# A change to a kernel

A Trainium2 kernel in Tile for eight cores. Each change is traced through the code before it is run; then its result is given, and at the end why.

## The inputs

From the reference program:

~~~python
kernel_name = 'mk_adaln_d1_jaxref_r8_0d9c51'
~~~

The reference program's inputs, by name, type and shape, before any split over the cores:

~~~text
L0_attn_x: bfloat16 [2, 1024, 256]
L0_attn_Wq: bfloat16 [256, 256]
L0_attn_bq: bfloat16 [256]
L0_attn_Wk: bfloat16 [256, 256]
L0_attn_bk: bfloat16 [256]
L0_attn_Wv: bfloat16 [256, 256]
L0_attn_bv: bfloat16 [256]
L0_attn_Wo: bfloat16 [256, 256]
L0_attn_bo: bfloat16 [256]
L0_ffn_gate_w: bfloat16 [32, 256]
L0_ffn_w1: bfloat16 [32, 256, 176]
L0_ffn_w2: bfloat16 [32, 176, 256]
L0_ffn_w3: bfloat16 [32, 256, 176]
L0_ffn_sw1: bfloat16 [256, 352]
L0_ffn_sw2: bfloat16 [352, 256]
L0_ffn_sw3: bfloat16 [256, 352]
L0_c: bfloat16 [2, 256]
L0_wmod: bfloat16 [256, 1536]
~~~

## The kernel

This version passes the check below. Parts that the changes do not touch are left out, as marked.

~~~python
import numpy as np
import concourse.bass as bass
import concourse.tile as tile
from concourse import mybir
import ml_dtypes
BF = mybir.dt.bfloat16
F32 = mybir.dt.float32
ACTF = mybir.ActivationFunctionType
ALU = mybir.AluOpType
AX = mybir.AxisListType
GROUPS = [list(range(8))]
NE = 32
NI = 176
CAP = 256.0
TINY = float(np.finfo(np.float32).tiny)
def input_shard_spec():
    ax = ("core_a", "core_b", "hbm")
    return {
        "L0_attn_x": (None, ax, None),
        "L0_attn_Wq": (None, ax),
        "L0_attn_Wk": (None, ax),
        "L0_attn_Wv": (None, ax),
        "L0_attn_bq": (ax,),
        "L0_attn_bk": (ax,),
        "L0_ffn_w1": (ax, None, None),
        "L0_ffn_w3": (ax, None, None),
    }
# ... lines 28 to 57 left out
    ident = np.eye(128, dtype=np.float32)
    neg = -30000.0
    mkk = np.tril(np.full((128, 128), neg, np.float32), -1)
# ... lines 61 to 69 left out
def kernel(tc, ins, outs):
# ... lines 71 to 80 left out
    with ExitStack() as st:
        sb = st.enter_context(tc.sbuf_pool(name="sb", bufs=1))
        wk = st.enter_context(tc.sbuf_pool(name="wk", bufs=2))
        ps = st.enter_context(tc.psum_pool(name="ps", bufs=1))
        BANK = 2048
        def scores_tile(name):
            return ps.tile([128, 1024], F32, name=name, tag="S", bufs=2, offset=0)
        def hidden_tile(name):
            return ps.tile([128, 1024], F32, name=name, tag="hh", bufs=3, offset=0)
        def bank(name, tag, k, bufs=1, dt=F32):
            return ps.tile([128, 512 if dt == F32 else 1024], dt, name=name, tag=tag, bufs=bufs, offset=k * BANK)
        def coll(dst, src, **kw):
            with tc.collective(replica_groups=GROUPS, shared_outs=[dst], sems=1) as cc:
                (r,) = cc.sems
                inc = cc.remote_dma_broadcast_einops(dst, src, remote_sem=r, **kw)
                cc.wait_inc(r, inc, acquire=[dst])
        wz = sb.tile([128, 512], BF, name="wz")
        nc.vector.memset(wz[:], 0.0)
        xo = sb.tile([128, 2, 256], BF, name="xo")
        nc.sync.dma_start(out=xo[:], in_=x.rearrange("b p d -> p b d"))
        c2 = sb.tile([2, 256], BF, name="c2")
        nc.scalar.dma_start(out=c2[:], in_=ins["L0_c"][:, :])
        mats = sb.tile([128, 6, 128], BF, name="mats")
        nc.sync.dma_start(out=mats[:], in_=mats_d[:, :, :])
        ident, mkk, ones, tri, sel, mkq = [mats[:, i, :] for i in range(6)]
        wmod = sb.tile([128, 2, 1536], BF, name="wmod")
        wmsrc = ins["L0_wmod"].rearrange("(j p) m -> p j m", p=128)
        nc.sync.dma_start(out=wmod[:, :, 0:512], in_=wmsrc[:, :, 0:512])
        auxl = sb.tile([128, 128], BF, name="auxl")
        nc.vector.memset(auxl[:], 0.0)
        brow = sb.tile([1, 2, 32], BF, name="brow")
        wqkv = sb.tile([128, 3, 2, 32], BF, name="wqkv")
# ... lines 113 to 116 left out
        w13m = sb.tile([128, 2, 4, 2, NI], BF, name="w13m")
        w13src = [ins["L0_ffn_" + n].rearrange("e (p j) i -> p e j i", j=2) for n in ["w1", "w3"]]
        pid = nc.sync.partition_id()
        auxr = sb.tile([128, 1024], BF, name="auxr")
        nc.vector.memset(auxr[:], 0.0)
        nc.sync.dma_start(out=auxr[0:7, :], in_=auxr_d[bass.ds(pid, 1), :, :].rearrange("g p t -> p (g t)"))
        wo = sb.tile([128, 2, 256], BF, name="wo")
        bvc = sb.tile([128, 2], BF, name="bvc")
        bor = sb.tile([1, 256], BF, name="bor")
        gw = sb.tile([32, 256], BF, name="gw")
        cwt = sb.tile([128, 2, 16], F32, name="cwt")
        negi = sb.tile([128, 32], F32, name="negi")
        def load_small(_):
            return [
                nc.sync.dma_start(out=w13m[:, 1], in_=w13src[1]),
                nc.sync.dma_start(out=wmod[:, :, 512:1536], in_=wmsrc[:, :, 512:1536]),
                nc.sync.dma_start(out=wo[:], in_=ins["L0_attn_Wo"].rearrange("(j p) m -> p j m", p=128)),
                nc.sync.dma_start(out=bvc[:], in_=ins["L0_attn_bv"].rearrange("(j p) -> p j", p=128)),
                nc.sync.dma_start(out=bor[:], in_=ins["L0_attn_bo"].rearrange("(o m) -> o m", o=1)),
                nc.sync.dma_start(out=gw[:], in_=ins["L0_ffn_gate_w"][:, :]),
                nc.sync.dma_start(out=cwt[:], in_=cw_d[bass.ds(pid, 1), :, :, :].rearrange("g p a k -> p (g a) k")),
                nc.sync.dma_start(out=negi[:], in_=negi_d[:, :]),
            ]
        w13 = [sb.tile([128, 4, 8, 352], BF, name="w13q%d" % q) for q in range(2)]
        w13o = [sb.tile([128, 4, 352], BF, name="w13o%d" % q) for q in range(2)]
        w2s = sb.tile([128, 47, 256], BF, name="w2s")
        sw13 = sb.tile([128, 2, 2, 352], BF, name="sw13")
        w2flat = ins["L0_ffn_w2"].rearrange("e i d -> (e i) d").rearrange("(p c) d -> p c d", c=44)
        def load_shared(_):
            return [nc.sync.dma_start(out=sw13[:, wi], in_=ins["L0_ffn_" + n].rearrange("(p j) i -> p j i", j=2))
                    for wi, n in enumerate(["sw1", "sw3"])] + [
                nc.sync.dma_start(out=w2s[:, 44:46, :], in_=ins["L0_ffn_sw2"][0:256, :].rearrange("(c p) d -> p c d", p=128)),
                nc.sync.dma_start(out=w2s[0:96, 46, :], in_=ins["L0_ffn_sw2"][256:352, :])]
        def load_w2(q):
            c = slice(0, 11) if q == 0 else slice(11, 44)
            return [nc.sync.dma_start(out=w2s[:, c, :], in_=w2flat[:, c, :])]
        def own_w13(q, wi, copy):
            for j in range(2):
                copy(out=w13o[q][:, 2 * wi + j, :].rearrange("p (e k c) -> p e k c", e=4, k=4),
                     in_=w13m[:, wi, :, j, :].rearrange("p e (k c) -> p e k c", k=4)[:, :, :, 22 * q:22 * q + 22])
        def send_w13(q, wi, n=1):
            coll(w13[q][:, 2 * wi:2 * wi + 2 * n], w13o[q][:, 2 * wi:2 * wi + 2 * n], repeat="R p a f -> S p a R f")
        mrk = sb.tile([1, 8], BF, name="mrk")
        def gated(slot, src, loads):
            m = nc.gpsimd.tensor_copy(out=mrk[:, slot:slot + 1], in_=src)
            for fn, i in loads:
                for d in fn(i):
                    tc.add_manual_dep(d.ins, m.ins.name, mybir.DependencyInfo(mybir.DependencyClass.Sync, mybir.DependencyReason.DATA), reason="weights behind the exchange")
        done = {}
        heap = []
        def start(t, gen):
            heap.append([t, len(heap), gen])
        def run():
            waiting = []
            now = 0.0
            while heap or waiting:
# ... lines 173 to 180 left out
                if isinstance(r, str):
                    if r in done:
                        heap.append([now, i, gen])
                    else:
                        waiting.append((r, i, gen))
                elif r is not None:
                    heap.append([now + r, i, gen])
                for w in [w for w in waiting if w[0] in done]:
                    waiting.remove(w)
                    heap.append([now, w[1], w[2]])
        def half(name, dt=F32, late=False):
            t = bank(name, "ml", 7) if late else bank(name, "m", 5, 3)
            return t[:] if dt == F32 else t[:].bitcast(dt)
        st.enter_context(tc.manual_schedule())
        junk = sb.tile([1, 8], F32, name="junk")
        nc.vector.memset(junk[:], 0.0)
        nc.scalar.activation(junk[:], junk[:], ACTF.Tanh)
        mhalf = sb.tile([128, 8], F32, name="mhalf")
        nc.vector.memset(mhalf[:], -0.5)
        wqp = sb.tile([128, 2, 128], BF, name="wqp")
        nc.vector.memset(wqp[:], 0.0)
        vau, kz = [], []
        for b in range(2):
            v = sb.tile([128, 8, 2, 17], BF, name="vau%d" % b)
            nc.vector.memset(v[:], 1.0)
            vau.append(v)
            kz.append(sb.tile([128, 2, 1024], BF, name="kz%d" % b))
        nc.gpsimd.memset(kz[0][:], 0.0)
        th = sb.tile([2, 256], F32, name="th")
        nc.scalar.dma_start(out=auxl[0:7, :], in_=auxl_d[:, :])
        nc.scalar.activation(th[:], c2[:], ACTF.Tanh, scale=0.5)
        nc.scalar.dma_start(out=w13m[:, 0], in_=w13src[0])
        sc = sb.tile([2, 256], BF, name="sc")
        def rstd(dst, var):
            nc.vector.tensor_scalar_add(out=dst, in0=var, scalar1=1e-5)
            nc.gpsimd.tensor_tensor(out=dst, in0=dst, in1=mhalf[:, 0:dst.shape[1]], op=ALU.pow)
        def warm(n):
            pw = half("pw")
            for i in range(n):
                nc.tensor.matmul(pw, lhsT=wz[:, 0:128], rhs=wz[:], start=True, stop=True)
        stt = sb.tile([128, 2, 6], F32, name="stt")
        mv = sb.tile([128, 2, 2], F32, name="mv")
        rs = sb.tile([128, 2], F32, name="rs")
# ... lines 224 to 227 left out
        rstd(rs[:], mv[:, :, 1])
        nc.gpsimd.memset(kz[1][:], 0.0)
        nc.vector.scalar_tensor_tensor(out=th[:], in0=th[:], scalar=1.0, in1=c2[:], op0=ALU.add, op1=ALU.mult)
        nc.vector.tensor_scalar_mul(out=sc[:], in0=th[:], scalar1=0.5)
        warm(7)
        ptp = half("ptp", BF)
        for j in range(2):
            nc.tensor.transpose(ptp[:, 4 * j:4 * j + 2], sc[:, j * 128:(j + 1) * 128], ident[0:2, 0:2])
        scT = sb.tile([128, 2, 2], BF, name="scT")
        nc.vector.tensor_copy(out=scT[:], in_=ptp[:, 0:8].rearrange("p (j k) -> p j k", j=2)[:, :, 0:2])
        xn = sb.tile([128, 2, 256], BF, name="xn")
        for b in range(2):
            nc.vector.tensor_scalar(out=xn[:, b, :], in0=xo[:, b, :], scalar1=mv[:, b, 0:1], scalar2=rs[:, b:b + 1], op0=ALU.subtract, op1=ALU.mult)
        pm1 = half("pm1")
        for k in range(4):
            for j in range(2):
                nc.tensor.matmul(pm1[:, 2 * k:2 * k + 2], lhsT=wmod[:, j, k * 128:(k + 1) * 128], rhs=scT[:, j, :], start=j == 0, stop=j == 1)
        sac = sb.tile([128, 2, 2], F32, name="sac")
        cac = sb.tile([128, 2, 2], F32, name="cac")
        pm1v = pm1[:, 0:8].rearrange("p (k j r) -> p k j r", k=2, j=2)
        nc.vector.tensor_copy(out=sac[:], in_=pm1v[:, 0])
        nc.vector.tensor_scalar_add(out=cac[:], in0=pm1v[:, 1], scalar1=1.0)
        scB = sb.tile([128, 2, 2, 128], BF, name="scB")
        for j in range(2):
            nc.gpsimd.tensor_copy(out=scB[:, j], in_=scT[:, j, :].unsqueeze(2).to_broadcast([128, 2, 128]))
        hTall = []
        for b in range(2):
            pt = half("pt", BF)
            hTo = sb.tile([128, 2, 128], BF, name="hTo%d" % b)
            for j in range(2):
                nc.tensor.transpose(pt[:, j * 128:(j + 1) * 128], xn[:, b, j * 128:(j + 1) * 128], ident)
            for j in range(2):
                if b == 0:
                    nc.vector.tensor_scalar(out=hTo[:, j, :], in0=pt[:, j * 128:(j + 1) * 128], scalar1=cac[:, j, b:b + 1], scalar2=sac[:, j, b:b + 1], op0=ALU.mult, op1=ALU.add)
                else:
                    nc.scalar.activation(hTo[:, j, :], pt[:, j * 128:(j + 1) * 128], ACTF.Identity, scale=cac[:, j, b:b + 1], bias=sac[:, j, b:b + 1])
            ha = sb.tile([128, 8, 256], BF, name="hTall%d" % b)
            hTall.append((ha, hTo))
        def gather_h(b):
            ha, hTo = hTall[b]
            coll(ha[:], hTo[:].rearrange("p j t -> p (j t)"), repeat="R p f -> S p R f")
# ... lines 269 to 279 left out
        auxt = sb.tile([128, 1024], BF, name="auxt")
        for hf in range(2):
            cs = slice(hf * 512, hf * 512 + 512)
            paux = scores_tile("paux")
            nc.tensor.matmul(paux[:, 0:512], lhsT=auxl[:, :], rhs=auxr[:, cs], start=True, stop=True)
            nc.scalar.copy(auxt[:, cs], paux[:, 0:512])
        gab = sb.tile([128, 2, 2, 256], F32, name="gab")
        sbc = sb.tile([128, 2, 2], F32, name="sbc")
        cbc = sb.tile([128, 2, 2], F32, name="cbc")
        gT = sb.tile([128, 2, 32], BF, name="gT")
        bvf = sb.tile([128, 2], F32, name="bvf")
        gs = sb.tile([128, 2, 256], F32, name="gs")
        g2 = sb.tile([128, 2, 256], F32, name="g2")
        def gains(gi, off):
            pg = half("pg", late=gi == 1)
            for b in range(2):
                for j in range(2):
                    nc.tensor.matmul(pg[:, b * 256:(b + 1) * 256], lhsT=scB[:, j, b], rhs=wmod[:, j, off:off + 256], start=j == 0, stop=j == 1)
            pgv = pg.rearrange("p (b d) -> p b d", b=2)
            if gi == 0:
                nc.vector.tensor_scalar_mul(out=g2[:], in0=pgv, scalar1=2.0)
                yield 1.0
            else:
                nc.scalar.activation(g2[:], pgv, ACTF.Copy, scale=2.0)
                yield "h2T1"
                yield 0.4
            nc.vector.tensor_scalar(out=gs[:], in0=g2[:], scalar1=0.0, scalar2=-0.5, op0=ALU.is_ge, op1=ALU.add)
            yield 1.0 + 0.6 * gi
            nc.vector.scalar_tensor_tensor(out=g2[:], in0=g2[:], scalar=-1.0, in1=g2[:], op0=ALU.mult, op1=ALU.max)
            yield 1.0 + 0.6 * gi
            nc.vector.scalar_tensor_tensor(out=gab[:, gi], in0=g2[:], scalar=0.5, in1=gs[:], op0=ALU.max, op1=ALU.mult)
            done["gains%d" % gi] = 1
        def mod2():
            yield from gains(0, 512)
        def mod2b():
            pm2 = half("pm2")
            for k, off in enumerate([768, 1024]):
                for jd in range(2):
                    for j in range(2):
                        nc.tensor.matmul(pm2[:, (2 * k + jd) * 2:(2 * k + jd) * 2 + 2],
                                         lhsT=wmod[:, j, off:off + 256].rearrange("p (q j) -> p j q", j=2)[:, jd, :],
                                         rhs=scT[:, j, :], start=j == 0, stop=j == 1)
            pm2v = pm2[:, 0:8].rearrange("p (k j r) -> p k j r", k=2, j=2)
            nc.vector.tensor_copy(out=sbc[:], in_=pm2v[:, 0])
            nc.vector.tensor_scalar_add(out=cbc[:], in0=pm2v[:, 1], scalar1=1.0)
            yield 0.8
            pgt = half("pgt", BF)
            for j in range(2):
                nc.tensor.transpose(pgt[:, j * 32:(j + 1) * 32], gw[:, :].rearrange("e (q j) -> e j q", j=2)[:, j, :], ident[0:32, 0:32])
            nc.vector.tensor_copy(out=gT[:], in_=pgt[:, 0:64].rearrange("p (j e) -> p j e", j=2))
            yield 0.8
            nc.vector.tensor_copy(out=bvf[:], in_=bvc[:])
            done["mod2"] = 1
        def mod3():
            yield "exp1"
            yield 0.05
            yield from gains(1, 1280)
        ENG = [mybir.EngineType.PE, mybir.EngineType.Activation, mybir.EngineType.DVE]
        qT = [sb.tile([128, 1024], BF, name="qk%d" % b) for b in range(2)]
        kT = kz
        sq = [sb.tile([128, 1024], BF, name="sq%d" % b) for b in range(2)]
        oks = [sb.tile([1, 1], mybir.dt.int32, name="ok%d" % b) for b in range(2)]
        def qkv(b):
            ha = hTall[b][0]
            pqks = []
            for hf in range(2):
                cs = slice(hf * 512, hf * 512 + 512)
                pqk = half("pqk")
                if b == 0:
                    nc.tensor.matmul(pqk, lhsT=auxl[:, :], rhs=auxr[:, cs], start=True, stop=False)
                for j in range(2):
                    nc.tensor.matmul(pqk.rearrange("p (r t) -> p r t", r=4), lhsT=wqp[:, j, :],
                                     rhs=ha[:, 4 * hf:4 * hf + 4, j * 128:(j + 1) * 128], start=b == 1 and j == 0, stop=j == 1)
                if b == 0:
                    nc.vector.tensor_copy(out=qT[b][:, cs], in_=pqk)
                    nc.scalar.copy(kT[b][0:32, 0, cs], pqk[64:96, :])
                    pqks.append(pqk)
                else:
                    nc.vector.tensor_tensor(out=qT[b][:, cs], in0=pqk, in1=auxt[:, cs], op=ALU.add)
                yield 0.7
            if b == 0:
                for hf in range(2):
                    cs = slice(hf * 512, hf * 512 + 512)
                    nc.vector.tensor_copy(out=kT[b][32:64, 1, cs], in_=pqks[hf][96:128, :])
            else:
                for h in range(2):
                    nc.gpsimd.tensor_copy(out=kT[b][32 * h:32 * h + 32, h, :], in_=qT[b][64 + 32 * h:96 + 32 * h, :])
            pv = half("pv")
            for t in range(8):
                for j in range(2):
                    nc.tensor.matmul(pv[:, t * 32:(t + 1) * 32], lhsT=ha[:, t, j * 128:(j + 1) * 128], rhs=wqkv[:, 2, j], start=j == 0, stop=j == 1)
            nc.vector.tensor_copy(out=vau[b][:, :, :, 0:16], in_=pv[:, 0:256].rearrange("p (t h r) -> p t h r", t=8, h=2))
            done["qkv%d" % b] = 1
        def scores_ok(b):
            yield "qkv%d" % b
            nc.vector.tensor_tensor(out=sq[b][:], in0=qT[b][:], in1=qT[b][:], op=ALU.mult)
            yield 1.2
            pn = half("pn")
            for t in range(8):
                nc.tensor.matmul(pn[:, t * 4:t * 4 + 4], lhsT=sq[b][:, t * 128:(t + 1) * 128], rhs=sel[:, 0:4], start=True, stop=True)
            mx = sb.tile([128, 2], BF, name="mx%d" % b)
            nc.vector.tensor_reduce(out=mx[:], in_=pn[:, 0:32].rearrange("p (t w h) -> p w t h", w=2, h=2), axis=AX.XY, op=ALU.max)
            yield 1.2
            for w in range(2):
                nc.tensor.matmul(pn[0:1, 128 + w * 128:256 + w * 128], lhsT=mx[:, w:w + 1], rhs=ident, start=True, stop=True)
            m1 = sb.tile([1, 2], F32, name="m1%d" % b)
            nc.vector.tensor_reduce(out=m1[:], in_=pn[0:1, 128:384].rearrange("p (w t) -> p w t", w=2), axis=AX.X, op=ALU.max)
            nc.vector.scalar_tensor_tensor(out=m1[:, 0:1], in0=m1[:, 0:1], scalar=1.0, in1=m1[:, 1:2], op0=ALU.mult, op1=ALU.mult)
            nc.vector.tensor_scalar(out=oks[b][:], in0=m1[:, 0:1], scalar1=57600.0, scalar2=None, op0=ALU.is_le)
            done["ok%d" % b] = 1
        def true_max(b, sp):
            mcol = wk.tile([128, 8, 128], BF, name="mcol", bufs=1)
            nc.vector.memset(mcol[:], 0.0)
            for h in range(2):
                for qi in range(8):
                    n = (qi + 1) * 128
                    mf = wk.tile([128, 2], F32, name="mf")
                    for c0 in range(0, n, 512):
                        w = min(512, n - c0)
                        nc.tensor.matmul(sp[:, 0:w], lhsT=qT[b][:, qi * 128:(qi + 1) * 128], rhs=kT[b][:, h, c0:c0 + w], start=True, stop=True)
                        if c0 + w == n:
                            nc.vector.tensor_tensor(out=sp[:, w - 128:w], in0=sp[:, w - 128:w], in1=mkq, op=ALU.add)
                        nc.vector.tensor_reduce(out=mf[:, c0 // 512:c0 // 512 + 1], in_=sp[:, 0:w], axis=AX.X, op=ALU.max)
                    if n > 512:
                        nc.vector.tensor_tensor(out=mf[:, 0:1], in0=mf[:, 0:1], in1=mf[:, 1:2], op=ALU.max)
                    c = 32 * h + 20
                    nc.vector.tensor_copy(out=mcol[:, qi, c:c + 1], in_=mf[:, 0:1])
                    nc.vector.tensor_tensor(out=mcol[:, qi, c + 1:c + 2], in0=mf[:, 0:1], in1=mcol[:, qi, c:c + 1], op=ALU.subtract)
            for hf in range(2):
                for t in range(4):
                    nc.tensor.matmul(sp[:, t * 128:(t + 1) * 128], lhsT=mcol[:, 4 * hf + t, :], rhs=ident, start=True, stop=True)
                hs = slice(hf * 512, hf * 512 + 512)
                nc.vector.tensor_tensor(out=qT[b][:, hs], in0=qT[b][:, hs], in1=sp[:, 0:512], op=ALU.subtract)
        def attend_true_max(b, ctx, pcs):
            sp = half("tm")
            true_max(b, sp)
            cx = wk.tile([64, 1024], BF, name="cx", bufs=1)
            nc.vector.memset(cx[:], 0.0)
            for c in range(2):
                for h in range(2):
                    for ki in range(4 * c + 4):
# ... lines 421 to 426 left out
                        p = wk.tile([128, 1024], BF, name="pTs", tag="pT%d" % (7 + ki % 2), bufs=1)
# ... lines 428 to 434 left out
            for h in range(2):
                rlf = wk.tile([128, 8], F32, name="rlf")
# ... lines 437 to 439 left out
        ctxs = [sb.tile([128, 8, 32], BF, name="ctx%d" % b) for b in range(2)]
        COMBOS = [[(0, 0)], [(0, 1), (0, 7)], [(0, 2), (0, 6)], [(0, 3), (0, 5)], [(0, 4), (1, 4)],
                  [(1, 0)], [(1, 1), (1, 7)], [(1, 2), (1, 6)], [(1, 3), (1, 5)]]
        VALUES = [[(0, 0)], [(0, 1), (0, 7)], [(0, 2), (0, 6)], [(0, 3), (0, 5)], [(0, 4)],
                  [(1, 0), (1, 4)], [(1, 1), (1, 7)], [(1, 2), (1, 6)], [(1, 3), (1, 5)]]
        def attend(b):
            q, ctx = qT[b], ctxs[b]
            yield "qkv%d" % b
            if b:
                yield "exp0"
                yield "ok1"
                okr = nc.values_load(oks[1][0:1, 0:1], engines=[mybir.EngineType.PE, mybir.EngineType.DVE])
                with tc.If(okr < 1):
                    true_max(1, half("tm"))
            pT = {}
            pcv = []
            def scores(ci):
                sp = scores_tile("sp")
                off = 0
                for h, ki in COMBOS[ci]:
                    n = 1024 - ki * 128
                    c0 = 0
                    while c0 < n:
                        w = min(n - c0, 512 - (off + c0) % 512)
                        first = c0 == 0
                        nc.tensor.matmul(sp[:, off + c0:off + c0 + w], lhsT=kT[b][:, h, ki * 128:(ki + 1) * 128],
                                         rhs=q[:, ki * 128 + c0:ki * 128 + c0 + w], start=True, stop=not first)
                        if first:
                            nc.tensor.matmul(sp[:, off:off + 128], lhsT=ident, rhs=mkk, start=False, stop=True)
                        c0 += w
                    off += n
                p = wk.tile([128, 1024], BF, name="pT%d" % ci, tag="pT%d" % ci, bufs=1)
                nc.scalar.activation(p[:, 0:off], sp[:, 0:off], ACTF.Exp, scale=0.25)
                off = 0
                for h, ki in COMBOS[ci]:
                    pT[(h, ki)] = p[:, off:off + 1024 - ki * 128]
                    off += 1024 - ki * 128
            left = [[ki + 1 for ki in range(8)] for _ in range(2)]
            def values(h, ki):
                for qi in range(ki, 8):
                    left[h][qi] -= 1
                    nc.tensor.matmul(pcv[h][:, qi, :], lhsT=pT[(h, ki)][:, (qi - ki) * 128:(qi - ki + 1) * 128],
                                     rhs=vau[b][:, ki, h, :], start=False, stop=not any(map(sum, left)))
            for ci in range(9):
                scores(ci)
                yield 0.95
                if ci == 2:
                    if b:
                        yield "ctx0"
                    pctx = bank("pctx", "pctx", 4)
                    pcv += [pctx[:, 136 * h:136 * h + 136].rearrange("p (t r) -> p t r", t=8) for h in range(2)]
                    nc.tensor.matmul(pctx[:, 0:272], lhsT=wz[:, 0:128], rhs=wz[:, 0:272], start=True, stop=False)
                if ci > 1:
                    for h, ki in VALUES[ci - 2]:
                        values(h, ki)
            done["exp%d" % b] = 1
            for ci in (7, 8):
                yield 0.1 if b else 0.95
                for h, ki in VALUES[ci]:
                    values(h, ki)
            pv4 = pctx[:, 0:272].rearrange("p (h t r) -> p t h r", h=2, t=8)
            rl = wk.tile([128, 8, 2], F32, name="rl")
            nc.vector.reciprocal(out=rl[:], in_=pv4[:, :, :, 16])
# ... lines 503 to 511 left out
        x1 = sb.tile([128, 2, 256], F32, name="x1")
        h2T = [sb.tile([128, 2, 128], BF, name="h2T%d" % b) for b in range(2)]
        wg = [sb.tile([128, 32], F32, name="wg%d" % b) for b in range(2)]
        wrep = [sb.tile([128, 128], BF, name="wrep%d" % b) for b in range(2)]
        cna = [sb.tile([128, 8, 32], BF, name="cna%d" % b) for b in range(2)]
        def mid(b):
            yield "ctx%d" % b
            cr = sb.tile([128, 8, 32], BF, name="cr%d" % b)
            coll(cr[:], ctxs[b][:], rearrange="R p S f -> S p R f")
            if b == 0:
                send_w13(1, 0, 2)
            else:
                done["cr1"] = 1
            yield 1.6 + 1.8 * b
            cT = sb.tile([128, 256], BF, name="cT%d" % b)
            pct = half("pct", BF, late=b == 1)
            for j in range(2):
                nc.tensor.transpose(pct[:, j * 128:(j + 1) * 128], cr[:, 4 * j:4 * j + 4, :].rearrange("p r f -> p (r f)"), ident)
            yield "mod2"
            for j in range(2):
                nc.vector.tensor_scalar_add(out=cT[:, j * 128:(j + 1) * 128], in0=pct[:, j * 128:(j + 1) * 128], scalar1=bvf[:, j:j + 1])
            yield 0.7 + 1.9 * b
            po = half("po", late=b == 1)
            nc.tensor.matmul(po[:, 0:256], lhsT=ones[0:1, :], rhs=bor[:, :], start=True, stop=False)
            for j in range(2):
                nc.tensor.matmul(po[:, 0:256], lhsT=cT[:, j * 128:(j + 1) * 128], rhs=wo[:, j, :], start=False, stop=j == 1)
            xx = x1[:, b, :]
            nc.vector.tensor_tensor(out=xx, in0=po[:, 0:256], in1=gab[:, 0, b, :], op=ALU.mult)
            nc.vector.tensor_tensor(out=xx, in0=xx, in1=xo[:, b, :], op=ALU.add)
            stt = sb.tile([128, 6], F32, name="sttb%d" % b)
            mv = sb.tile([128, 2], F32, name="mvb%d" % b)
            rs = sb.tile([128, 1], F32, name="rsb%d" % b)
# ... lines 544 to 548 left out
            xn2 = sb.tile([128, 2, 128], BF, name="xn2%d" % b)
            nc.vector.tensor_scalar(out=xn2[:].rearrange("p j q -> p q j"), in0=xx, scalar1=mv[:, 0:1], scalar2=rs[:], op0=ALU.subtract, op1=ALU.mult)
            yield 1.3 + 0.3 * b
            pt2 = half("pt2", BF, late=b == 1)
            for j in range(2):
                nc.tensor.transpose(pt2[:, j * 128:(j + 1) * 128], xn2[:, j, :], ident)
            for j in range(2):
                nc.vector.tensor_scalar(out=h2T[b][:, j, :], in0=pt2[:, j * 128:(j + 1) * 128],
                                        scalar1=cbc[:, j, b:b + 1], scalar2=sbc[:, j, b:b + 1], op0=ALU.mult, op1=ALU.add)
            done["h2T%d" % b] = 1
            yield 0.9 + 0.8 * b
            plg = half("plg", late=b == 1)
            for j in range(2):
                nc.tensor.matmul(plg[:, 0:32], lhsT=h2T[b][:, j, :], rhs=gT[:, j, :], start=j == 0, stop=j == 1)
            ew = sb.tile([128, 32], F32, name="ew%d" % b)
            mk = sb.tile([128, 32], BF, name="mk%d" % b)
            m8 = sb.tile([128, 8], F32, name="m8%d" % b)
            nm = sb.tile([128, 1], F32, name="nm%d" % b)
            ssum = sb.tile([128, 1], F32, name="ssum%d" % b)
            key = sb.tile([128, 32], F32, name="key%d" % b)
            nc.vector.tensor_reduce(out=nm[:], in_=plg[:, 0:32], axis=AX.X, op=ALU.max, negate=True)
            nc.scalar.activation(ew[:], plg[:, 0:32], ACTF.Exp, bias=nm[:], accum_out=ssum[:])
            done["ew%d" % b] = 1
# ... lines 572 to 576 left out
            nc.vector.max(out=m8[:], in_=key[:])
            nc.vector.tensor_scalar(out=mk[:], in0=key[:], scalar1=m8[:, 5:6], scalar2=None, op0=ALU.is_ge)
            yield 1.6
            pcn = half("pcn", late=b == 1)
            nc.tensor.matmul(pcn[:, 0:32], lhsT=ones, rhs=mk[:], start=True, stop=True)
            nc.tensor.matmul(pcn[:, 32:64], lhsT=tri, rhs=mk[:], start=True, stop=True)
            cnt = sb.tile([128, 32], BF, name="cnt%d" % b)
            bas = sb.tile([128, 32], F32, name="bas%d" % b)
            bas2 = sb.tile([128, 32], F32, name="basl%d" % b)
            nc.vector.tensor_copy(out=cnt[:], in_=pcn[:, 0:32])
            nc.vector.tensor_copy(out=bas2[:], in_=pcn[:, 32:64])
            coll(cna[b][:], cnt[:], repeat="R p f -> S p R f")
            done["cna%d" % b] = 1
            nc.vector.tensor_tensor(out=wg[b][:], in0=ew[:], in1=mk[:], op=ALU.mult)
            yield 1.3 + 0.3 * b
            tmpc = sb.tile([128, 32, 8 + 8 * b], F32, name="tmpc%d" % b)
# ... lines 593 to 599 left out
            wgb = sb.tile([128, 32, 4], BF, name="wgb%d" % b)
            nc.vector.scalar_tensor_tensor(out=wgb[:], in0=bas[:].unsqueeze(2).to_broadcast([128, 32, 4]), scalar=CAP, in1=wg[b][:].unsqueeze(2).to_broadcast([128, 32, 4]), op0=ALU.is_lt, op1=ALU.mult)
            yield 1.0 - 0.4 * b
            pwr = half("pwr", late=True)
            nc.tensor.matmul(pwr[:, 0:128], lhsT=wgb[:].rearrange("p e k -> p (e k)"), rhs=ident, start=True, stop=True)
            nc.vector.tensor_copy(out=wrep[b][:], in_=pwr[:, 0:128])
            done["wg%d" % b] = 1
        every = sb.tile([128, 2, 8, 256], BF, name="every")
        def experts(b):
            yield "h2T%d" % b
            yield "moe0" if b else "ctx1"
            if b == 0:
                yield "ew0"
            slots, hid = {}, {}
            st8 = {"n": 0}
            def lhs(wi, j, c):
                if c >= 44:
                    w = min(128, 352 - (c - 44) * 128)
                    return sw13[:, wi, j, (c - 44) * 128:(c - 44) * 128 + w], w
                return w13[c // 22][:, 2 * wi + j].rearrange("p r f -> p (r f)")[:, c % 22:2816:22], 128
            def chunks(g):
                return [44, 45, 46] if g == 0 else list(range(4 * g - 4, 4 * g))
            def l1(g):
                hh = hidden_tile("hh")
                for wi in range(2):
                    for i, c in enumerate(chunks(g)):
                        for j in range(2):
                            lw, w = lhs(wi, j, c)
                            nc.tensor.matmul(hh[0:w, wi * 512 + i * 128:wi * 512 + (i + 1) * 128], lhsT=lw, rhs=h2T[b][:, j, :], start=j == 0, stop=j == 1)
                sl = wk.tile([128, 512], BF, name="silu", bufs=3)
                if g == 0:
                    nc.scalar.activation(sl[:, 0:256], hh[:, 0:256], ACTF.Silu)
                    nc.scalar.activation(sl[0:96, 256:384], hh[0:96, 256:384], ACTF.Silu)
                else:
                    nc.scalar.activation(sl[:], hh[:, 0:512], ACTF.Silu)
                slots[g] = (hh, sl)
            def gate(g):
                hh, sl = slots.pop(g)
                hw = wk.tile([128, 512], BF, name="hw", bufs=12)
                hid[g] = hw
                if g == 0:
                    nc.vector.tensor_tensor(out=hw[:, 0:256], in0=hh[:, 512:768], in1=sl[:, 0:256], op=ALU.mult)
                    nc.vector.tensor_tensor(out=hw[0:96, 256:384], in0=hh[0:96, 768:896], in1=sl[0:96, 256:384], op=ALU.mult)
                else:
                    nc.vector.tensor_tensor(out=hw[:], in0=hh[:, 512:1024], in1=sl[:], op=ALU.mult)
            def route(g):
                hv = hid[g][:].rearrange("p (c t) -> p c t", c=4)
                eng = nc.vector if b else nc.gpsimd
                eng.tensor_tensor(out=hv, in0=hv, in1=wrep[b][:].unsqueeze(1).to_broadcast([128, 4, 128]), op=ALU.mult)
            def l2(g):
                hw = hid.pop(g)
                for i, c in enumerate(chunks(g)):
                    w = 96 if c == 46 else 128
                    nc.tensor.matmul(y[:, 0:256], lhsT=hw[0:w, i * 128:(i + 1) * 128], rhs=w2s[0:w, c, :], start=st8["n"] == 0, stop=st8["n"] == 46)
                    st8["n"] += 1
            LAG = 4 if b else 5
            y = None
            known = False
            routed = 1
            for n in range(12 + LAG):
                if n < 12:
                    l1(n)
                if n >= LAG and not known:
                    yield "wg%d" % b
                    known = True
                if 0 < n < 13:
                    gate(n - 1)
# ... lines 667 to 671 left out
                if n > LAG:
                    if y is None:
                        yield "y0" if b else "ctx1"
                        y = bank("y", "y", 6)
                    l2(n - LAG - 1)
                if n == 11:
                    done["moe%d" % b] = 1
                yield 1.58 if LAG < n < 12 else 1.1 if n < 12 else 0.35
            l2(11)
            assert st8["n"] == 47
            yield "gains1"
            yo = wk.tile([128, 256], F32, name="yo")
            ob = wk.tile([128, 256], BF, name="ob")
# ... lines 685 to 688 left out
            ov = out[b].rearrange("(r p) d -> p r d", p=128)
            nc.sync.dma_start(out=ov[:, 0:4], in_=every[:, b, 0:4, :])
            (nc.scalar if b else nc.sync).dma_start(out=ov[:, 4:8], in_=every[:, b, 4:8, :])
        def w_first():
            yield "qkv0"
            for wi in range(2):
                own_w13(0, wi, nc.vector.tensor_copy)
            send_w13(0, 0, 2)
            gated(0, hTall[1][0][0:1, 0, 0:1], [(load_shared, 0), (load_w2, 0)])
            yield 7.0
            for wi in range(2):
                own_w13(1, wi, nc.gpsimd.tensor_copy)
            yield "cna0"
            gated(2, cna[0][0:1, 0, 0:1], [(load_w2, 1)])
        start(18.4, qkv(0))
        start(20.6, attend(0))
        start(18.0, w_first())
        start(22.4, scores_ok(0))
        start(23.8, qkv(1))
        start(22.4, scores_ok(1))
        start(25.0, attend(1))
        start(21.7, mod2())
        start(22.2, mod2b())
        start(33.5, mod3())
        start(28.0, mid(0))
        start(30.0, mid(1))
# ... lines 715 to 718 left out
~~~

## The check

Each version is built for the chip and then run in the instruction-level simulator with its race detector on. The run must end, and the outputs must be finite and agree with the reference within bounds. A version can fail by a data race, a semaphore race, a deadlock, NaN or inf, wrong values, a read of memory that it has not written, or a refusal by the build. The simulator fills memory that was never written with NaN and refuses most reads of bytes that still belong to an earlier tile. Tile gives a tile its slot at its first write; tiles of one tag take their slots in the order in which the code first writes them, while other ready work may be reordered; a deadlock over slots is found when the kernel is built.

## Change 1, to the kernel above

~~~diff
--- before.py
+++ after.py
@@ -83,10 +83,8 @@
         wk = st.enter_context(tc.sbuf_pool(name="wk", bufs=2))
         ps = st.enter_context(tc.psum_pool(name="ps", bufs=1))
         BANK = 2048
-        def scores_tile(name):
-            return ps.tile([128, 1024], F32, name=name, tag="S", bufs=2, offset=0)
-        def hidden_tile(name):
-            return ps.tile([128, 1024], F32, name=name, tag="hh", bufs=3, offset=0)
+        def big(name):
+            return ps.tile([128, 1024], F32, name=name, tag="S", bufs=3, offset=0)
         def bank(name, tag, k, bufs=1, dt=F32):
             return ps.tile([128, 512 if dt == F32 else 1024], dt, name=name, tag=tag, bufs=bufs, offset=k * BANK)
         def coll(dst, src, **kw):
@@ -142,14 +140,16 @@
         w2s = sb.tile([128, 47, 256], BF, name="w2s")
         sw13 = sb.tile([128, 2, 2, 352], BF, name="sw13")
         w2flat = ins["L0_ffn_w2"].rearrange("e i d -> (e i) d").rearrange("(p c) d -> p c d", c=44)
-        def load_shared(_):
+        def load_sw13(_):
             return [nc.sync.dma_start(out=sw13[:, wi], in_=ins["L0_ffn_" + n].rearrange("(p j) i -> p j i", j=2))
-                    for wi, n in enumerate(["sw1", "sw3"])] + [
+                    for wi, n in enumerate(["sw1", "sw3"])]
+        def load_sw2(_):
+            return [
                 nc.sync.dma_start(out=w2s[:, 44:46, :], in_=ins["L0_ffn_sw2"][0:256, :].rearrange("(c p) d -> p c d", p=128)),
                 nc.sync.dma_start(out=w2s[0:96, 46, :], in_=ins["L0_ffn_sw2"][256:352, :])]
         def load_w2(q):
-            c = slice(0, 11) if q == 0 else slice(11, 44)
-            return [nc.sync.dma_start(out=w2s[:, c, :], in_=w2flat[:, c, :])]
+            cs = [(0, 12)] if q == 0 else [(12, 28), (28, 44)]
+            return [nc.sync.dma_start(out=w2s[:, c0:c1, :], in_=w2flat[:, c0:c1, :]) for c0, c1 in cs]
         def own_w13(q, wi, copy):
             for j in range(2):
                 copy(out=w13o[q][:, 2 * wi + j, :].rearrange("p (e k c) -> p e k c", e=4, k=4),
@@ -188,9 +188,12 @@
                 for w in [w for w in waiting if w[0] in done]:
                     waiting.remove(w)
                     heap.append([now, w[1], w[2]])
-        def half(name, dt=F32, late=False):
-            t = bank(name, "ml", 7) if late else bank(name, "m", 5, 3)
+        def half(name, dt=F32):
+            t = bank(name, "m", 7)
             return t[:] if dt == F32 else t[:].bitcast(dt)
+        def front(name, dt=F32):
+            t = big(name)
+            return t[:, 0:512] if dt == F32 else t[:, 0:512].bitcast(dt)
         st.enter_context(tc.manual_schedule())
         junk = sb.tile([1, 8], F32, name="junk")
         nc.vector.memset(junk[:], 0.0)
@@ -215,7 +218,7 @@
             nc.vector.tensor_scalar_add(out=dst, in0=var, scalar1=1e-5)
             nc.gpsimd.tensor_tensor(out=dst, in0=dst, in1=mhalf[:, 0:dst.shape[1]], op=ALU.pow)
         def warm(n):
-            pw = half("pw")
+            pw = front("pw")
             for i in range(n):
                 nc.tensor.matmul(pw, lhsT=wz[:, 0:128], rhs=wz[:], start=True, stop=True)
         stt = sb.tile([128, 2, 6], F32, name="stt")
@@ -230,7 +233,7 @@
         nc.vector.scalar_tensor_tensor(out=th[:], in0=th[:], scalar=1.0, in1=c2[:], op0=ALU.add, op1=ALU.mult)
         nc.vector.tensor_scalar_mul(out=sc[:], in0=th[:], scalar1=0.5)
         warm(7)
-        ptp = half("ptp", BF)
+        ptp = front("ptp", BF)
         for j in range(2):
             nc.tensor.transpose(ptp[:, 4 * j:4 * j + 2], sc[:, j * 128:(j + 1) * 128], ident[0:2, 0:2])
         scT = sb.tile([128, 2, 2], BF, name="scT")
@@ -238,7 +241,7 @@
         xn = sb.tile([128, 2, 256], BF, name="xn")
         for b in range(2):
             nc.vector.tensor_scalar(out=xn[:, b, :], in0=xo[:, b, :], scalar1=mv[:, b, 0:1], scalar2=rs[:, b:b + 1], op0=ALU.subtract, op1=ALU.mult)
-        pm1 = half("pm1")
+        pm1 = front("pm1")
         for k in range(4):
             for j in range(2):
                 nc.tensor.matmul(pm1[:, 2 * k:2 * k + 2], lhsT=wmod[:, j, k * 128:(k + 1) * 128], rhs=scT[:, j, :], start=j == 0, stop=j == 1)
@@ -252,7 +255,7 @@
             nc.gpsimd.tensor_copy(out=scB[:, j], in_=scT[:, j, :].unsqueeze(2).to_broadcast([128, 2, 128]))
         hTall = []
         for b in range(2):
-            pt = half("pt", BF)
+            pt = front("pt", BF)
             hTo = sb.tile([128, 2, 128], BF, name="hTo%d" % b)
             for j in range(2):
                 nc.tensor.transpose(pt[:, j * 128:(j + 1) * 128], xn[:, b, j * 128:(j + 1) * 128], ident)
@@ -280,7 +283,7 @@
         auxt = sb.tile([128, 1024], BF, name="auxt")
         for hf in range(2):
             cs = slice(hf * 512, hf * 512 + 512)
-            paux = scores_tile("paux")
+            paux = big("paux")
             nc.tensor.matmul(paux[:, 0:512], lhsT=auxl[:, :], rhs=auxr[:, cs], start=True, stop=True)
             nc.scalar.copy(auxt[:, cs], paux[:, 0:512])
         gab = sb.tile([128, 2, 2, 256], F32, name="gab")
@@ -291,7 +294,7 @@
         gs = sb.tile([128, 2, 256], F32, name="gs")
         g2 = sb.tile([128, 2, 256], F32, name="g2")
         def gains(gi, off):
-            pg = half("pg", late=gi == 1)
+            pg = half("pg")
             for b in range(2):
                 for j in range(2):
                     nc.tensor.matmul(pg[:, b * 256:(b + 1) * 256], lhsT=scB[:, j, b], rhs=wmod[:, j, off:off + 256], start=j == 0, stop=j == 1)
@@ -344,7 +347,7 @@
             pqks = []
             for hf in range(2):
                 cs = slice(hf * 512, hf * 512 + 512)
-                pqk = half("pqk")
+                pqk = half("pqk") if b else front("pqk") if hf == 0 else bank("pqk", "pctx", 6)[:]
                 if b == 0:
                     nc.tensor.matmul(pqk, lhsT=auxl[:, :], rhs=auxr[:, cs], start=True, stop=False)
                 for j in range(2):
@@ -380,6 +383,7 @@
             mx = sb.tile([128, 2], BF, name="mx%d" % b)
             nc.vector.tensor_reduce(out=mx[:], in_=pn[:, 0:32].rearrange("p (t w h) -> p w t h", w=2, h=2), axis=AX.XY, op=ALU.max)
             yield 1.2
+            pn = half("pn")
             for w in range(2):
                 nc.tensor.matmul(pn[0:1, 128 + w * 128:256 + w * 128], lhsT=mx[:, w:w + 1], rhs=ident, start=True, stop=True)
             m1 = sb.tile([1, 2], F32, name="m1%d" % b)
@@ -446,15 +450,15 @@
             q, ctx = qT[b], ctxs[b]
             yield "qkv%d" % b
             if b:
-                yield "exp0"
                 yield "ok1"
                 okr = nc.values_load(oks[1][0:1, 0:1], engines=[mybir.EngineType.PE, mybir.EngineType.DVE])
                 with tc.If(okr < 1):
                     true_max(1, half("tm"))
+                yield "exp0"
             pT = {}
             pcv = []
             def scores(ci):
-                sp = scores_tile("sp")
+                sp = big("sp")
                 off = 0
                 for h, ki in COMBOS[ci]:
                     n = 1024 - ki * 128
@@ -482,19 +486,19 @@
                                      rhs=vau[b][:, ki, h, :], start=False, stop=not any(map(sum, left)))
             for ci in range(9):
                 scores(ci)
-                yield 0.95
-                if ci == 2:
+                yield 0.92
+                if ci == 3:
                     if b:
                         yield "ctx0"
-                    pctx = bank("pctx", "pctx", 4)
+                    pctx = bank("pctx", "pctx", 6)
                     pcv += [pctx[:, 136 * h:136 * h + 136].rearrange("p (t r) -> p t r", t=8) for h in range(2)]
                     nc.tensor.matmul(pctx[:, 0:272], lhsT=wz[:, 0:128], rhs=wz[:, 0:272], start=True, stop=False)
-                if ci > 1:
-                    for h, ki in VALUES[ci - 2]:
+                if ci > 2:
+                    for h, ki in VALUES[ci - 3]:
                         values(h, ki)
             done["exp%d" % b] = 1
-            for ci in (7, 8):
-                yield 0.1 if b else 0.95
+            for ci in (6, 7, 8):
+                yield 0.1 if b else 0.9
                 for h, ki in VALUES[ci]:
                     values(h, ki)
             pv4 = pctx[:, 0:272].rearrange("p (h t r) -> p t h r", h=2, t=8)
@@ -519,19 +523,21 @@
             cr = sb.tile([128, 8, 32], BF, name="cr%d" % b)
             coll(cr[:], ctxs[b][:], rearrange="R p S f -> S p R f")
             if b == 0:
+                gated(0, hTall[1][0][0:1, 0, 0:1], [(load_sw13, 0)])
                 send_w13(1, 0, 2)
+                gated(1, hTall[1][0][0:1, 0, 0:1], [(load_sw2, 0), (load_w2, 0)])
             else:
                 done["cr1"] = 1
             yield 1.6 + 1.8 * b
             cT = sb.tile([128, 256], BF, name="cT%d" % b)
-            pct = half("pct", BF, late=b == 1)
+            pct = half("pct", BF)
             for j in range(2):
                 nc.tensor.transpose(pct[:, j * 128:(j + 1) * 128], cr[:, 4 * j:4 * j + 4, :].rearrange("p r f -> p (r f)"), ident)
             yield "mod2"
             for j in range(2):
                 nc.vector.tensor_scalar_add(out=cT[:, j * 128:(j + 1) * 128], in0=pct[:, j * 128:(j + 1) * 128], scalar1=bvf[:, j:j + 1])
             yield 0.7 + 1.9 * b
-            po = half("po", late=b == 1)
+            po = half("po")
             nc.tensor.matmul(po[:, 0:256], lhsT=ones[0:1, :], rhs=bor[:, :], start=True, stop=False)
             for j in range(2):
                 nc.tensor.matmul(po[:, 0:256], lhsT=cT[:, j * 128:(j + 1) * 128], rhs=wo[:, j, :], start=False, stop=j == 1)
@@ -549,7 +555,7 @@
             xn2 = sb.tile([128, 2, 128], BF, name="xn2%d" % b)
             nc.vector.tensor_scalar(out=xn2[:].rearrange("p j q -> p q j"), in0=xx, scalar1=mv[:, 0:1], scalar2=rs[:], op0=ALU.subtract, op1=ALU.mult)
             yield 1.3 + 0.3 * b
-            pt2 = half("pt2", BF, late=b == 1)
+            pt2 = half("pt2", BF)
             for j in range(2):
                 nc.tensor.transpose(pt2[:, j * 128:(j + 1) * 128], xn2[:, j, :], ident)
             for j in range(2):
@@ -557,7 +563,7 @@
                                         scalar1=cbc[:, j, b:b + 1], scalar2=sbc[:, j, b:b + 1], op0=ALU.mult, op1=ALU.add)
             done["h2T%d" % b] = 1
             yield 0.9 + 0.8 * b
-            plg = half("plg", late=b == 1)
+            plg = half("plg")
             for j in range(2):
                 nc.tensor.matmul(plg[:, 0:32], lhsT=h2T[b][:, j, :], rhs=gT[:, j, :], start=j == 0, stop=j == 1)
             ew = sb.tile([128, 32], F32, name="ew%d" % b)
@@ -577,7 +583,7 @@
             nc.vector.max(out=m8[:], in_=key[:])
             nc.vector.tensor_scalar(out=mk[:], in0=key[:], scalar1=m8[:, 5:6], scalar2=None, op0=ALU.is_ge)
             yield 1.6
-            pcn = half("pcn", late=b == 1)
+            pcn = half("pcn")
             nc.tensor.matmul(pcn[:, 0:32], lhsT=ones, rhs=mk[:], start=True, stop=True)
             nc.tensor.matmul(pcn[:, 32:64], lhsT=tri, rhs=mk[:], start=True, stop=True)
             cnt = sb.tile([128, 32], BF, name="cnt%d" % b)
@@ -600,16 +606,15 @@
             wgb = sb.tile([128, 32, 4], BF, name="wgb%d" % b)
             nc.vector.scalar_tensor_tensor(out=wgb[:], in0=bas[:].unsqueeze(2).to_broadcast([128, 32, 4]), scalar=CAP, in1=wg[b][:].unsqueeze(2).to_broadcast([128, 32, 4]), op0=ALU.is_lt, op1=ALU.mult)
             yield 1.0 - 0.4 * b
-            pwr = half("pwr", late=True)
+            pwr = half("pwr")
             nc.tensor.matmul(pwr[:, 0:128], lhsT=wgb[:].rearrange("p e k -> p (e k)"), rhs=ident, start=True, stop=True)
             nc.vector.tensor_copy(out=wrep[b][:], in_=pwr[:, 0:128])
             done["wg%d" % b] = 1
         every = sb.tile([128, 2, 8, 256], BF, name="every")
         def experts(b):
             yield "h2T%d" % b
-            yield "moe0" if b else "ctx1"
-            if b == 0:
-                yield "ew0"
+            yield "moe0" if b else "ew0"
+            yield "exp1"
             slots, hid = {}, {}
             st8 = {"n": 0}
             def lhs(wi, j, c):
@@ -620,7 +625,7 @@
             def chunks(g):
                 return [44, 45, 46] if g == 0 else list(range(4 * g - 4, 4 * g))
             def l1(g):
-                hh = hidden_tile("hh")
+                hh = big("hh")
                 for wi in range(2):
                     for i, c in enumerate(chunks(g)):
                         for j in range(2):
@@ -644,7 +649,7 @@
                     nc.vector.tensor_tensor(out=hw[:], in0=hh[:, 512:1024], in1=sl[:], op=ALU.mult)
             def route(g):
                 hv = hid[g][:].rearrange("p (c t) -> p c t", c=4)
-                eng = nc.vector if b else nc.gpsimd
+                eng = nc.gpsimd if b == 0 and g % 2 else nc.vector
                 eng.tensor_tensor(out=hv, in0=hv, in1=wrep[b][:].unsqueeze(1).to_broadcast([128, 4, 128]), op=ALU.mult)
             def l2(g):
                 hw = hid.pop(g)
@@ -652,7 +657,7 @@
                     w = 96 if c == 46 else 128
                     nc.tensor.matmul(y[:, 0:256], lhsT=hw[0:w, i * 128:(i + 1) * 128], rhs=w2s[0:w, c, :], start=st8["n"] == 0, stop=st8["n"] == 46)
                     st8["n"] += 1
-            LAG = 4 if b else 5
+            LAG = 6 if b else 8
             y = None
             known = False
             routed = 1
@@ -672,11 +677,11 @@
                 if n > LAG:
                     if y is None:
                         yield "y0" if b else "ctx1"
-                        y = bank("y", "y", 6)
+                        y = bank("y", "pctx", 6)
                     l2(n - LAG - 1)
                 if n == 11:
                     done["moe%d" % b] = 1
-                yield 1.58 if LAG < n < 12 else 1.1 if n < 12 else 0.35
+                yield 1.58 if LAG < n < 12 else 1.1 if n < 12 else 0.6
             l2(11)
             assert st8["n"] == 47
             yield "gains1"
@@ -694,7 +699,6 @@
             for wi in range(2):
                 own_w13(0, wi, nc.vector.tensor_copy)
             send_w13(0, 0, 2)
-            gated(0, hTall[1][0][0:1, 0, 0:1], [(load_shared, 0), (load_w2, 0)])
             yield 7.0
             for wi in range(2):
                 own_w13(1, wi, nc.gpsimd.tensor_copy)
@@ -704,11 +708,11 @@
         start(20.6, attend(0))
         start(18.0, w_first())
         start(22.4, scores_ok(0))
-        start(23.8, qkv(1))
+        start(23.0, qkv(1))
         start(22.4, scores_ok(1))
         start(25.0, attend(1))
-        start(21.7, mod2())
-        start(22.2, mod2b())
+        start(29.5, mod2())
+        start(28.6, mod2b())
         start(33.5, mod3())
         start(28.0, mid(0))
         start(30.0, mid(1))
~~~

### Trace

1. The hunks in order.
- `big` replaces `scores_tile` and `hidden_tile`: tag "S", three slots of 4096 bytes, banks 0-1, 2-3, 4-5.
- `load_shared` splits into `load_sw13` and `load_sw2`; `load_w2` uses column ranges (0,12), (12,28), (28,44).
- `half` has one slot, tag "m", bank 7; `front` is the first 512 columns of an S tile. Tag "ml" goes.
- `warm`, `ptp`, `pm1`, `pt` go to `front`; `paux` to `big`; `pg` to "m".
- `qkv`: for b=0 the first `pqk` is in S and the second in tag "pctx", bank 6; for b=1 in "m".
- `scores_ok` takes a second `pn`.
- `attend`: the `If` moves before `yield "exp0"`; values lag by three trips; `pctx` moves to bank 6; yields change.
- `mid`: two `gated` calls added; all PSUM tiles in "m".
- `experts`: waits for exp1; `hh` in S; route engines, LAG 8 and 6, `y` in "pctx".
- `w_first` loses a `gated`; start times of `qkv(1)`, `mod2`, `mod2b` change.

2. Do PSUM ranges still overlap? S fills banks 0-5, "pctx" bank 6, "m" bank 7: 12288 + 2048 + 2048 = 16384 bytes, exactly the eight banks the Trainium skill gives per partition in its PSUM page. No two tags now share a bank; `y` and `pctx` share one tag. Every matmul output stays within 512 fp32 columns of one bank.

3. With a single "m" slot, is any tile read after another "m" tile is first written?
- `pg`: the read into `g2` precedes the first yield in both branches.
- `pm2`: both copies precede `yield 0.8`; `pgt` likewise.
- `pqk` for b=1: the add with `auxt` precedes `yield 0.7`. `pv`: copied in the same stretch.
- `po`, `pt2`, `pcn`, `pwr`: read before the next yield. The printed reads of `plg` are too; lines 572 to 576 are left out.

4. `pn` was held over `yield 1.2`, and `qkv(1)` at 23.0 falls between 22.4 and 23.6. The new `pn = half("pn")` ends the first tile at the `mx` reduction. The second tile writes 128:256 and 256:384 on partition 0 and reads `pn[0:1, 128:384]`, all written. That closes it.

5. `pct` is the exception: transposes, then `yield "mod2"`, then the read. If `mod2b` were still to allocate `pm2`, that write would wait for `pct`, whose read comes after `done["mod2"]`: a slot deadlock. Clocks decide, taking `run` to pop the least time (part of it left out). `qkv(0)` starts at 18.4 and finishes at 19.8. `attend(0)` starts at 20.6; nine yields of 0.92 end at 28.88, three of 0.9 at 31.58, so ctx0 is no earlier than 31.58. `mid(0)` takes `pct` at 33.18 or later. `mod2b` starts at 28.6 and finishes at 30.2; `mod2` takes `pg` at 29.5. The name is done, so `heap.append([now, i, gen])` resumes `mid` at the same time. `mod3` begins `pg` after exp1, about 37.2. `mid(1)` takes its `pct` about 40.9. No printed "m" allocation falls between.

6. Is `gab[:, 0]` written before `mid(0)` reads it, since no name guards it? `gains(0)` yields three times 1.0 from 29.5, so the write is traced at 32.5. The read is after ctx0 + 1.6 + 0.7, at least 33.88. The order holds with about 1.4 to spare, and Tile makes the dependence.

7. `pqks` for b=0: the S tile lives from 18.4 and the "pctx" tile from 19.1, both last read at 19.8. `attend(0)` first takes S at 20.6 and "pctx" near 24.3. No cycle. `pqk` is 512 wide in each case, so `rearrange(..., r=4)` keeps shape.

8. Attention values: trips 3 to 8 run VALUES[0] to [5], then (6, 7, 8) run the rest; all nine occur. Trip 3 uses pT0; trip 8 uses VALUES[5], with (1,4) from COMBOS[4], already computed. `attend(1)` writes pT6 at about 34.4, after `attend(0)` read pT6 at 29.78; pT8's last read is at 31.58, before its rewrite about 36.2. `yield "ctx0"` precedes the second `pctx`.

9. The moved `If`: ok1 comes at 24.4 + 2.4 = 26.8. `true_max(1, ...)` changes `qT[1]` after `sq` and the `kT[1]` copies, and before `scores(0)`. It uses bank 7 while `pctx` of batch 0 accumulates in bank 6, so no zero region is touched. `attend_true_max` is partly left out; its printed part takes one "m" tile.

10. S in the experts: `l1(n)` allocates while `hh` n-1 is unread, two live. `yield "exp1"` keeps score tiles away. Let T be moe0. Batch 1 takes a slot at T and T+1.1 while batch 0's `hh` 11 is live: three. `gate(11)` is at T+1.58, before the next allocation at T+2.2. The three `silu` slots follow the same order. During `yield "wg0"` at n=8, `hh` 7 and 8 are held, but nobody else needs S.

11. `hw`, 12 slots, LAG 8: at n=9 gates 0 to 8 are live, then `l2(0)`. At T, gates 3 to 10 remain. Batch 1's first `hw` takes the twelfth slot; batch 0's gate 11 reuses slot 0, freed at n=9. Batch 1's fourth further tile at T+4.4 needs `l2(3)`, traced at T+1.58; the one at T+5.5 needs `l2(4)`, T+2.18. LAG 6 stays below 12. After n=19 does `l2(10)`, `l2(11)` makes 47 matmuls. Scheduling of `route` is left out; its new engine choice has SBUF operands only, legal on GpSimd.

12. Does `y` in "pctx" collide? `y0` is first written after ctx1 and `y1` after y0; both guards stand before `bank("y", "pctx", 6)`.

13. Weights: 0:12, 12:28, 28:44, 44:46 and 0:96 of 46 cover w2s. sw13 and sw2 loads are traced in `mid(0)` at ctx0, before `yield "h2T0"` lets `l1(0)` read. `load_w2(1)` follows cna0, which precedes wg0; chunk 12 is first used by `l2(4)` after wg0. `mrk` slots 0, 1, 2 fit eight columns. The gate source `hTall[1]` of the two calls in `mid(0)` arrived long before, so the sync queue does not wait in a circle there. `own_w13(1)` is at 26.8, before `send_w13(1, 0, 2)`.

14. Weighing: no printed line yields a certain fault. The riskiest access is `pct` in one "m" slot across `yield "mod2"`; `mod2b` finishing at 30.2 against 33.18 closes it. Remaining doubt lies in left-out lines, where a late read of an "m" tile would deadlock. The forecast is a pass.

Verdict before the run: it passes the check (chance of passing: 80 in 100).

### Result

The version passed the check.

## Why change 1 passed

A near version deadlocked:

~~~text
concourse.bass_interp.DeadlockException: Deadlock detected!
Tile pqk_367 (needed by I-368, InstMatmult from kernel.py::354) is waiting for a slot of tag 'm' of pool 'ps' (bufs=1); all of that tag's slots are held by pn_356.
If the tiles on a line above must be live at the same time, raise bufs= for their tag or give some of them another tag.
If tiles on the same bytes must be live at the same time, give one of them other bytes, for example with offset= or a larger ring window.
Core 0, ins I-369, InstMatmult from kernel.py::354 deadlocked waiting for instruction I-368, InstMatmult from kernel.py::354 to start in instruction I-369
[cut]
~~~

From that version to this one:

~~~diff
--- before.py
+++ after.py
@@ -384,4 +384,5 @@
             nc.vector.tensor_reduce(out=mx[:], in_=pn[:, 0:32].rearrange("p (t w h) -> p w t h", w=2, h=2), axis=AX.XY, op=ALU.max)
             yield 1.2
+            pn = half("pn")
             for w in range(2):
                 nc.tensor.matmul(pn[0:1, 128 + w * 128:256 + w * 128], lhsT=mx[:, w:w + 1], rhs=ident, start=True, stop=True)
@@ -446,5 +447,4 @@
         VALUES = [[(0, 0)], [(0, 1), (0, 7)], [(0, 2), (0, 6)], [(0, 3), (0, 5)], [(0, 4)],
                   [(1, 0), (1, 4)], [(1, 1), (1, 7)], [(1, 2), (1, 6)], [(1, 3), (1, 5)]]
-        zero_reg = nc.gpsimd.to_reg(0.0)
         def attend(b):
             q, ctx = qT[b], ctxs[b]
@@ -466,6 +466,9 @@
                     while c0 < n:
                         w = min(n - c0, 512 - (off + c0) % 512)
+                        first = c0 == 0
                         nc.tensor.matmul(sp[:, off + c0:off + c0 + w], lhsT=kT[b][:, h, ki * 128:(ki + 1) * 128],
-                                         rhs=q[:, ki * 128 + c0:ki * 128 + c0 + w], start=True, stop=True)
+                                         rhs=q[:, ki * 128 + c0:ki * 128 + c0 + w], start=True, stop=not first)
+                        if first:
+                            nc.tensor.matmul(sp[:, off:off + 128], lhsT=ident, rhs=mkk, start=False, stop=True)
                         c0 += w
                     off += n
@@ -474,6 +477,4 @@
                 off = 0
                 for h, ki in COMBOS[ci]:
-                    nc.gpsimd.affine_select(out=p[:, off:off + 128], in_=p[:, off:off + 128], pattern=[[1, 128]], compare_op=ALU.is_ge,
-                                            fill=zero_reg, base=0, channel_multiplier=-1)
                     pT[(h, ki)] = p[:, off:off + 1024 - ki * 128]
                     off += 1024 - ki * 128
~~~

The change cuts tag "m" from three slots (`bank(name, "m", 5, 3)`) to one (`bank(name, "m", 7)`). The weakest place is therefore `scores_ok`, which in the near version kept one `pn` across its second `yield 1.2`.

By the printed starts, taking `run` (partly left out) to pop the least time, `scores_ok(0)` first writes `pn` at 22.4 + 1.2 = 23.6 and returns at 24.8. `qkv(1)`, started at 23.0, asks for its second `pqk` at 23.7. In the near version that tile's slot is still held, because matmuls into `pn[0:1, ...]` are yet to be traced. Those matmuls stand behind the `pqk` matmuls in the scheduled order, so neither can proceed. The message names exactly this pair: `pqk_367` waiting for tag 'm' (bufs=1), held by `pn_356`. That it is the `hf == 1` tile is likely, not stated.

`pn = half("pn")` after the yield ends the first tile at the `mx` reduction, before the yield; the second is written and read with no yield between. The affine_select and mask edits take no "m" tile. In the starting kernel three slots protected the long-lived `pn`.

The deciding rule, that a tile keeps its slot until its last access, is read from the message; the stated slot rule gives only the start, at the first write.

On a chip. No chip run of this version is shown, and a pass in the simulator leaves that open.

The trace in hindsight. The forecast was right. Step 4 decided it: it names the shared slot, the yield and the second `pn`.

Its window is false: "`qkv(1)` at 23.0 falls between 22.4 and 23.6". `pn` is not yet allocated then; it is taken at 23.6 and would be held to 24.8. By the printed starts the colliding tile is the second `pqk` at 23.7, not the first at 23.0.

The other times recount correctly, among them 31.58, 33.18, 37.2 and 40.9, and so do the 47 matmuls. Step 11 miscounts one tile: the `hw` at T+4.4 is batch 1's fourth in all, from `gate(3)`, and so its third further one; the need for `l2(3)` stands. Steps 5, 9, 11 and 13 rested partly on left-out lines of `run`, `attend`, `attend_true_max` and `experts`, or on an unprinted gather. The pass settles for this check the doubt in step 14 about a late read of an "m" tile; the true-max arms are not shown to have run.

To carry over. When a PSUM tag's slots are cut to one under a manual schedule, list each tile of that tag accessed on both sides of a yield, and check by the start times whether another generator first writes that tag between its first and last access.
